# A change to a kernel

A Trainium2 kernel in raw Bass. Each change is traced through the code before it is run; then its result is given, and at the end why.

## The inputs

From the reference program:

~~~python
kernel_name = 'mk_vit_tower_d4_tok_img256_r4_e3ad93'
~~~

The reference program's inputs, by name, type and shape:

~~~text
x: float32 [4, 64, 64, 64]
L0_tok_norm_w: float32 [64]
L0_tok_norm_b: float32 [64]
L0_tok_fc_w: float32 [1, 64]
L0_tok_fc_b: float32 [1]
L0_attn_W_fx: float32 [512, 64]
L0_attn_b_fx: float32 [512]
L0_attn_W_x: float32 [512, 64]
L0_attn_b_x: float32 [512]
L0_attn_W_slice: float32 [64, 64]
L0_attn_b_slice: float32 [64]
L0_attn_temperature: float32 [1, 8, 1, 1]
L0_attn_hy_in_w: float32 [1168, 512]
L0_attn_hy_conv_w: float32 [640, 3]
L0_attn_hy_conv_b: float32 [640]
L0_attn_hy_dt_bias: float32 [8]
L0_attn_hy_A_log: float32 [8]
L0_attn_hy_D: float32 [8]
L0_attn_hy_fcD_w: float32 [8, 512]
L0_attn_hy_norm_w: float32 [512]
L0_attn_hy_out_w: float32 [512, 512]
L0_attn_out_w: float32 [64, 512]
L0_attn_out_b: float32 [64]
L0_ffn_Wr: float32 [64, 8]
L0_ffn_br: float32 [8]
L0_ffn_W1: float32 [8, 64, 128]
L0_ffn_b1: float32 [8, 128]
L0_ffn_W2: float32 [8, 128, 64]
L0_ffn_b2: float32 [8, 64]
L0_ffn_gamma: float32 [64]
L0_ffn_beta: float32 [64]
L1_attn_ln_w: float32 [2, 64]
L1_attn_ln_b: float32 [2, 64]
L1_attn_in_w: float32 [2, 256, 64]
L1_attn_out_w: float32 [2, 64, 128]
L1_attn_conv_w_f: float32 [2, 128, 4]
L1_attn_conv_b_f: float32 [2, 128]
L1_attn_xproj_w_f: float32 [2, 48, 128]
L1_attn_dt_w_f: float32 [2, 128, 16]
L1_attn_dt_b_f: float32 [2, 128]
L1_attn_A_log_f: float32 [2, 128, 16]
L1_attn_Dp_f: float32 [2, 128]
L1_attn_conv_w_r: float32 [2, 128, 4]
L1_attn_conv_b_r: float32 [2, 128]
L1_attn_xproj_w_r: float32 [2, 48, 128]
L1_attn_dt_w_r: float32 [2, 128, 16]
L1_attn_dt_b_r: float32 [2, 128]
L1_attn_A_log_r: float32 [2, 128, 16]
L1_attn_Dp_r: float32 [2, 128]
L1_attn_normf_w: float32 [64]
L1_attn_normf_b: float32 [64]
L1_ffn_attention_mask: float32 [8, 1, 1, 1024]
L1_ffn_wr: float32 [64, 1]
L1_ffn_br: float32 [1]
L1_ffn_w1: float32 [64, 256]
L1_ffn_b1: float32 [256]
L1_ffn_w2: float32 [256, 64]
L1_ffn_b2: float32 [64]
L2_attn_A: float32 [64]
L2_attn_Bv: float32 [64]
L2_attn_C: float32 [64, 48]
L2_attn_M: float32 [48, 8, 1]
L2_attn_M_phi_plus: float32 [24, 64, 64]
L2_attn_M_phi_minus: float32 [24, 64, 64]
L2_ffn_router_w1: float32 [64, 32]
L2_ffn_router_b1: float32 [32]
L2_ffn_router_w2: float32 [32, 6]
L2_ffn_router_b2: float32 [6]
L2_ffn_expert_w1: float32 [6, 64, 64]
L2_ffn_expert_b1: float32 [6, 64]
L2_ffn_expert_w2: float32 [6, 64, 64]
L2_ffn_expert_b2: float32 [6, 64]
L2_ffn_expert_w3: float32 [6, 64, 64]
L2_ffn_expert_b3: float32 [6, 64]
L3_attn_A_diag: float32 [64]
L3_attn_B: float32 [64, 64, 2]
L3_attn_C: float32 [64, 64, 2]
L3_attn_D: float32 [64]
L3_attn_dt: float32 [64]
L3_ffn_Wq_pk: float32 [64, 512]
L3_ffn_pk_keys: float32 [2, 64, 8, 32]
L3_ffn_Wq: float32 [64, 512]
L3_ffn_keys_table: float32 [32768, 64]
L3_ffn_values_table: float32 [32768, 64]
L3_ffn_Wo: float32 [512, 64]
~~~

## The kernel

This version passes the check below. Parts that the changes do not touch are left out, as marked.

~~~python
from contextlib import ExitStack
import numpy as np
import concourse.bass as bass
from concourse import mybir
ALU = mybir.AluOpType
ACT = mybir.ActivationFunctionType
F32 = mybir.dt.float32
I32 = mybir.dt.int32
U32 = mybir.dt.uint32
AX = mybir.AxisListType.X
P = 128
B, D, SEQ = 4, 64, 2048
# ... lines 13 to 15 left out
CH = 512
# ... lines 17 to 19 left out
class Scope:
# ... lines 21 to 26 left out
    def __exit__(self, *e):
        done = self.ctx.__exit__(*e)
        if self.sems and e[0] is None:
# ... lines 30 to 35 left out
    def sb(self, name, shape, dt=F32):
        return self.ctx.enter_context(self.nc.sbuf_tensor(f"{self.name}_{name}", list(shape), dt))
    def ps(self, name, shape, dt=F32):
        return self.ctx.enter_context(self.nc.psum_tensor(f"{self.name}_{name}", list(shape), dt))
    def sem(self, name, pool_dma=False):
        self.sems.append(self.ctx.enter_context(self.nc.semaphore(f"{self.name}_{name}")))
        if pool_dma:
            self.pool_sems.append(self.sems[-1])
        return self.sems[-1]
# ... lines 45 to 48 left out
def norm_turn(nc, name, h, hn, ident, hT=None, ln=None):
    with Scope(nc, name) as s:
# ... lines 51 to 57 left out
        def _(dve):
# ... lines 59 to 70 left out
            for b in range(B):
                t = slice(b * TPB, (b + 1) * TPB)
                dve.wait_ge(rooted, b + 1)
                dve.reciprocal(rstd[:, t], rstd[:, t])
                dve.drain()
                last = dve.tensor_tensor(hn[:, t, :], hn[:, t, :], bc(rstd[:, t], D), ALU.mult)
                if ln is not None:
# ... lines 78 to 83 left out
        def _(act):
# ... lines 85 to 93 left out
            if hT is not None:
                for c in range(NC):
                    act.wait_ge(turns, c + 1)
                    act.activation(hT[0:D, c * CH:(c + 1) * CH], turned[c % 2][:].rearrange("d a p -> d (a p)"),
                                   ACT.Copy).then_inc(copied, 1)
        if hT is not None:
# ... lines 100 to 112 left out
def pack_cols(spec):
    at, n = {}, 0
    for name, rows, cols in spec:
        at[name] = (rows, n, cols)
        n += cols
    return at, n
# ... lines 119 to 121 left out
def select_top(nc, name, score, keep, k, ones, upper, rank=None):
    cols = score.shape[2]
    with Scope(nc, name) as s:
        trial, key, sign, took = (s.sb(n, [P, B], I32) for n in ("trial", "key", "sign", "took"))
        at = s.sb("at", [P, B, cols])
# ... lines 127 to 133 left out
        n_counts, n_ranks = 33, 1 if rank is None else 2
# ... lines 135 to 146 left out
        def _(dve):
            done = [0]
            def count_where(op, values):
                dve.drain()
                dve.tensor_tensor(at[:], score[:], bc(values.bitcast(F32), cols), op)
                dve.drain()
                dve.tensor_reduce(count[:], at[:], AX, ALU.add).then_inc(counted, 1)
# ... lines 154 to 187 left out
            last = dve.tensor_tensor(keep[:], keep[:], at[:], ALU.add)
            if rank is not None:
# ... lines 190 to 227 left out
def image_scores(nc, A, xt, score, ident):
    rows = A["l0_rows"]
    with Scope(nc, "l0i") as s:
# ... lines 231 to 260 left out
        def _(act):
            for k in range(B * G):
                act.wait_ge(turns, k + 1)
                act.activation(xt[:, 8 * k:8 * k + 8, :], turned[k % 2][:], ACT.Copy).then_inc(copied, 1)
# ... lines 265 to 267 left out
        def _(dve):
# ... lines 269 to 291 left out
            dve.reciprocal(var[:], var[:])
# ... lines 293 to 296 left out
HD, GS, HI = 8, 64, 512
NSTATE, HK = 64, 3
CJ = HI // P
# ... lines 300 to 312 left out
def slice_weights(nc, A, h, ident, ones, swT, rawT):
    with Scope(nc, "pw") as s0:
# ... lines 315 to 317 left out
        with Scope(nc, "pf") as s:
# ... lines 319 to 335 left out
            def _(dve):
# ... lines 337 to 339 left out
                dve.reciprocal(temp[:], temp[:])
# ... lines 341 to 346 left out
        with nc.Fori(0, B) as b:
            with Scope(nc, "pb") as u:
# ... lines 349 to 357 left out
                made, lowered, expd, ready = u.sem("made"), u.sem("lowered"), u.sem("expd"), u.sem("ready")
# ... lines 359 to 399 left out
                def _(act):
                    def fetch(c):
# ... lines 402 to 404 left out
                        act.activation(hTt[0:D, c % 2, :], T[:], ACT.Copy).then_inc(fetched, 1)
                    def keep(t):
                        act.wait_ge(flipped, t + 1)
                        act.activation(swT[:, b, :, t * P:(t + 1) * P], X2[t % 2][:], ACT.Copy).then_inc(kept, 1)
                    act.wait_ge(copied, 1)
                    fetch(0)
                    for t in range(TPB):
# ... lines 412 to 414 left out
                        act.activation(sw[:, t % SRING], sw[:, t % SRING], ACT.Exp).then_inc(expd, 1)
# ... lines 416 to 420 left out
                def _(dve):
# ... lines 422 to 429 left out
                    for t in range(TPB):
                        if t + 1 < TPB:
                            lower(t + 1)
                        dve.wait_ge(expd, t + 1)
                        dve.tensor_reduce(tot[:, t % SRING], sw[:, t % SRING], AX, ALU.add)
                        dve.drain()
                        dve.reciprocal(tot[:, t % SRING], tot[:, t % SRING])
# ... lines 437 to 447 left out
def mixer_inputs(nc, A, ident, rawT, xcv, zs, dt_dram, dA_dram):
    with Scope(nc, "qi") as s0:
        uT = s0.sb("uT", [P, CJ, BL])
        with Scope(nc, "qa") as s:
# ... lines 452 to 456 left out
            loaded, made, scaled, turned = (s.sem(n) for n in ("loaded", "made", "scaled", "turned"))
# ... lines 458 to 462 left out
            def _(pe):
                pe.wait_ge(loaded, 16)
                for b in range(B):
                    if b >= 2:
                        pe.wait_ge(scaled, b - 1)
# ... lines 468 to 471 left out
                for b in range(B):
                    pe.wait_ge(scaled, b + 1)
# ... lines 474 to 478 left out
            def _(dve):
                for b in range(B):
# ... lines 481 to 484 left out
                    dve.reciprocal(den[:], den[:])
                    dve.drain()
                    dve.tensor_tensor(us[:, b, :].rearrange("g (h d) -> g h d", h=HD), U[b % 2][:, :, 0:D], bc(den[:], D),
                                      ALU.mult).then_inc(scaled, 1)
# ... lines 489 to 492 left out
        with Scope(nc, "qp") as s:
# ... lines 494 to 518 left out
            def _(pe):
# ... lines 520 to 523 left out
                for g, m in groups:
                    at = HI + (g * P if g <= CJ else HI + NSTATE)
                    for k in range(CJ):
                        last = pe.matmul(X[0:m, g, :], inw[:, k, at:at + m], uT[:, k, :], start=(k == 0),
# ... lines 528 to 535 left out
            def _(act):
                act.wait_ge(loaded, 48)
                act.wait_ge(made, 1)
                act.activation(dt[:], T[:], ACT.Identity, bias=dpar[:, 0:1]).then_inc(mag, 1)
                act.activation(e[:], T[:], ACT.Abs, bias=dpar[:, 0:1]).then_inc(mag, 1)
                act.wait_ge(mag, 2)
                act.activation(e[:], e[:], ACT.Exp, scale=-1.0).then_inc(mag, 1)
                act.wait_ge(mag, 3)
                act.activation(q[:], e[:], ACT.Ln, bias=1.0).then_inc(mag, 1)
# ... lines 545 to 548 left out
                act.activation(dA[:], dt[:], ACT.Exp, scale=dpar[:, 2:3]).then_inc(mag, 1)
                act.wait_ge(zeroed, 1)
                act.wait_ge(made, 2)
                for g, m in groups:
                    act.activation(pad[0:m, g, :, HK - 1:], X[0:m, g, :].rearrange("p (b l) -> p b l", b=B),
                                   ACT.Copy).then_inc(copied, 1)
                act.wait_ge(made, 3)
                act.activation(zs[:], Z[:], ACT.Silu)
                for g, m in groups:
                    act.wait_ge(convd, g + 1)
                    act.activation(xcv[0:m, g], xcv[0:m, g], ACT.Silu, bias=cpar[0:m, g, HK:HK + 1])
            @block.vector
            def _(dve):
# ... lines 562 to 570 left out
                dve.reciprocal(r[:], r[:])
# ... lines 572 to 585 left out
def mixer_scan(nc, A, ident, xcv, zs, dt_dram, dA_dram, ow):
    with Scope(nc, "qs") as s:
# ... lines 588 to 601 left out
        crossed, mixed, mixer, squared = s.sem("crossed"), s.sem("mixed"), s.sem("mixer"), s.sem("squared")
# ... lines 603 to 607 left out
        def _(sp):
# ... lines 609 to 614 left out
            for b in range(B):
                if b >= 2:
                    sp.wait_ge(mixed, b - 1)
                sp.dma_start(dA[:, b % 2], dA_b[b:b + 1].broadcast_to((GS, 2 * HD, GS))).then_inc(decayed[b % 2], 16)
        @block.tensor
        def _(pe):
            pe.wait_ge(params, 80)
            for b in range(B):
# ... lines 623 to 632 left out
                pe.wait_ge(mixed, b + 1)
# ... lines 634 to 656 left out
        def _(act):
            for b in range(B):
# ... lines 659 to 661 left out
                act.activation(ygT[:, :, b * GS:(b + 1) * GS], G1[:], ACT.Copy).then_inc(copied, 1)
        @block.vector
        def _(dve):
            dve.tensor_copy(eye[:], bm(ident[0:GS, 0:GS], HD))
            dve.wait_ge(params, 80)
            for b in range(B):
# ... lines 668 to 693 left out
                dve.tensor_tensor(mt[:, :, 0:GS - 1], mt[:, :, 0:GS - 1], dec[:, 1, :, 1:GS], ALU.add).then_inc(mixed, 1)
# ... lines 695 to 710 left out
                dve.reciprocal(ms[:], ms[:])
# ... lines 712 to 750 left out
def l0_ffn(nc, A, h, ident, ones, upper, dram):
    with Scope(nc, "l0f") as s0:
# ... lines 753 to 762 left out
        with nc.Fori(0, B) as b:
            with Scope(nc, "l0b") as u:
# ... lines 765 to 772 left out
                fetched, mixed, made, active = u.sem("fetched", pool_dma=True), u.sem("mixed"), u.sem("made"), u.sem("active")
# ... lines 774 to 787 left out
                def _(pe):
# ... lines 789 to 802 left out
                    pe.wait_ge(mixed, 1)
# ... lines 804 to 816 left out
                def _(act):
                    def bias(c):
# ... lines 819 to 821 left out
                        act.activation(yT[:, c % 2, :], Y[c % 2][:], ACT.Identity, bias=b2s[:, 0:1]).then_inc(biased, 1)
                    act.wait_ge(fetched, 32 * K0)
                    act.wait_ge(mixed, 1)
                    for k in range(4 * K0):
# ... lines 826 to 828 left out
                        act.activation(hid[:, k % 2, :], X2[k % 2][:], ACT.Gelu,
                                       bias=w2[:, k % K0, D:D + 1]).then_inc(active, 1)
                        if k % K0 == 0 and k >= K0:
                            bias(k // K0 - 1)
                    bias(3)
                @block.vector
                def _(dve):
# ... lines 836 to 843 left out
                    dve.tensor_tensor(w2m[:], w2[:, :, 0:D], bc(mw[:], D), ALU.mult).then_inc(mixed, 1)
# ... lines 845 to 854 left out
def route(nc, A, hT, ones, ident, chosen, rows1, rows2, par):
    with Scope(nc, "l0r") as s:
        wr, br, sel = s.sb("wr", [D, E0]), s.sb("br", [B, E0]), s.sb("sel", [B, B, P])
        mean, p = s.sb("mean", [D, B]), s.sb("p", [B, E0])
        red, scale, pick = s.sb("red", [B, 2]), s.sb("scale", [B, E0]), s.sb("pick", [B, 2 * K0])
# ... lines 860 to 863 left out
        loaded, meaned, made, ready, expd = (s.sem(n) for n in ("loaded", "meaned", "made", "ready", "expd"))
# ... lines 865 to 889 left out
        def _(act):
            for i in range(2):
                act.wait_ge(ready, i + 1)
                act.activation(p[:], p[:], ACT.Exp, accum_out=red[:, 1:2]).then_inc(expd, 1)
            act.wait_ge(ready, 3)
            act.activation(sh[:, 1:2], sh[:, 1:2], ACT.Exp).then_inc(expd, 1)
        @block.vector
        def _(dve):
            def softmax(i):
# ... lines 899 to 902 left out
                dve.wait_ge(expd, i + 1)
                dve.reciprocal(red[:, 1:2], red[:, 1:2])
# ... lines 905 to 914 left out
            dve.tensor_scalar(scale[:], load[:], float(SEQ) / CAPACITY, 1.0, ALU.mult, ALU.max)
            dve.drain()
            dve.reciprocal(scale[:], scale[:])
            dve.drain()
            dve.tensor_tensor(p[:], p[:], scale[:], ALU.mult)
# ... lines 920 to 929 left out
            dve.wait_ge(expd, 3)
            dve.tensor_scalar(red[:, 0:1], sh[:, 1:2], 1.0, None, ALU.add)
            dve.drain()
            dve.reciprocal(pick[:, K0:K0 + 1], red[:, 0:1])
# ... lines 934 to 942 left out
DI, DS, DR, DC, LAYERS = 2 * D, 16, 16, 4, 2
# ... lines 944 to 983 left out
def mamba_layer(nc, A, layer, hh, ident, sel, c_dram):
    PD = DC + 1 + 1 + 1 + DS
    with Scope(nc, f"m{layer}w") as s:
# ... lines 987 to 990 left out
        with Scope(nc, f"m{layer}p") as u:
# ... lines 992 to 1024 left out
            def _(act):
                act.wait_ge(flipped, 1)
                act.activation(inwT[:], turn[:, 0:D], ACT.Copy).then_inc(turned, 1)
# ... lines 1028 to 1041 left out
def mamba_scan(nc, layer, hh, ident, sel, inw, outw, par, negA, xpw, dtw, taps, c_dram):
# ... lines 1043 to 1058 left out
    with Scope(nc, f"m{layer}") as u:
# ... lines 1060 to 1140 left out
        def _(pe):
# ... lines 1142 to 1150 left out
            def convolve(use, r, c, some):
                for i in some:
# ... lines 1153 to 1155 left out
                    at = (2 * pad - i if r else i) + c * CH
                    last = pe.matmul(bank(use), taps[:, r, i, :], hT[:, at:at + CH], start=(i == 0), stop=(i == DC - 1))
# ... lines 1158 to 1225 left out
        def _(act):
# ... lines 1227 to 1231 left out
            def take(use):
                name, q, c = use
                r = q % 2
                if name == "turn":
                    shown(use)
                    act.activation(hT[:, pad + c * CH:pad + (c + 1) * CH], bank(use)[0:D], ACT.Copy).then_inc(x_taken, 1)
                elif name == "conv":
                    shown(use)
                    act.activation(xc[:, r, ch(c)], bank(use), ACT.Identity, bias=par[:, r, DC:DC + 1]).then_inc(x_taken, 1)
                elif name == "list":
# ... lines 1242 to 1245 left out
                    act.activation(listf[:, ch(c)], bank(use), ACT.Copy)
                    act.activation(split[:, r, ch(c)], bank(use), ACT.Copy).then_inc(x_taken, 1)
                elif name == "step":
                    shown(use)
                    act.activation(dt[:, r, ch(c)], bank(use), ACT.Identity, bias=par[:, r, DC + 1:DC + 2])
                    act.activation(dtx[:, r, ch(c)], bank(use), ACT.Abs, bias=par[:, r, DC + 1:DC + 2]).then_inc(x_taken, 1)
                    act.drain()
                    act.activation(dtx[:, r, ch(c)], dtx[:, r, ch(c)], ACT.Exp, scale=-1.0)
                elif name == "one":
# ... lines 1255 to 1259 left out
                    act.activation(bank(use), dtx[:, r, ch(c)], ACT.Identity, bias=1.0).then_inc(x_made, 1)
                elif name == "log":
                    if c == 0:
                        act.wait_ge(x_taken, X_at["one", q, 3] + 1)
                        act.activation(dtx[:, r], dtx[:, r], ACT.Ln, bias=1.0)
                        act.drain()
                    fresh(use)
                    act.activation(bank(use), dtx[:, r, ch(c)], ACT.Copy).then_inc(x_made, 1)
                elif name == "gate":
                    shown(use)
                    act.activation(gate[:, ch(c)], X, ACT.Copy).then_inc(x_taken, 1)
                elif name == "high":
# ... lines 1272 to 1274 left out
                    act.activation(W[:, 1, PE_COLS:], ysum[:, r, PE_COLS:], ACT.Copy).then_inc(x_made, 1)
                else:
                    shown(use)
                    act.activation(hh[:, TPB * q + 8 * c:TPB * q + 8 * c + 8, :],
                                   X.rearrange("p (t d) -> p t d", d=D), ACT.Copy).then_inc(x_taken, 1)
            def round_again(q):
                act.wait_ge(left, q + 1)
                act.activation(split[64:P, q % 2], listf[64:P], ACT.Copy).then_inc(rounded, 1)
# ... lines 1283 to 1285 left out
            def decay(k):
# ... lines 1287 to 1291 left out
                act.activation(dA[:, k % 2], dt[:, q % 2], ACT.Exp,
                               scale=negA[:, q % 2, n:n + 1]).then_inc(decayed, 1)
            def begin(q):
                decay(DS * q)
                if q % 2 == 0:
                    act.activation(ysum[:, q // 2 % 2], xc[:, 0], ACT.Copy,
                                   scale=par[:, 0, DC + 2:DC + 3]).then_inc(direct, 1)
# ... lines 1299 to 1391 left out
def l1_ffn(nc, A, h, ident, ones, upper, dram):
    keep_n = SEQ // 2 - 1
    with Scope(nc, "l1f") as s0:
# ... lines 1395 to 1418 left out
        with nc.Fori(0, B) as b:
            with Scope(nc, "l1b") as u:
# ... lines 1421 to 1453 left out
                def _(act):
                    for k in range(8):
# ... lines 1456 to 1458 left out
                        act.activation(hid[:, k // 2 % 2, k % 2, :], X2[k % 2][:], ACT.Gelu_apprx_tanh,
                                       bias=b1[:, k % 2:k % 2 + 1]).then_inc(active, 1)
# ... lines 1461 to 1471 left out
SK, ST, TAPS = 48, D, 8
# ... lines 1473 to 1477 left out
def l2_attn(nc, A, h, ident, dram):
    with Scope(nc, "l2a") as s0:
# ... lines 1480 to 1483 left out
        with Scope(nc, "l2m") as s:
# ... lines 1485 to 1487 left out
            loaded, scaled, made = s.sem("loaded"), s.sem("scaled"), s.sem("made")
# ... lines 1489 to 1497 left out
            def _(pe):
                pe.wait_ge(scaled, 1)
# ... lines 1500 to 1505 left out
            def _(dve):
# ... lines 1507 to 1514 left out
                dve.tensor_tensor(cb[:, 0, first:first + 1], cb[:, 0, first:first + 1], csum[:, 0:1],
                                  ALU.add).then_inc(scaled, 1)
# ... lines 1517 to 1526 left out
        with nc.Fori(0, B) as b:
            with Scope(nc, "l2r") as u:
# ... lines 1529 to 1558 left out
                def _(act):
                    act.wait_ge(used, HS)
                    for i in range(2):
                        for parity in range(2):
                            last = act.activation(yT[:, i * HALF + parity:(i + 1) * HALF:2],
                                                  Y[parity * D:(parity + 1) * D, i * CH:(i + 1) * CH], ACT.Copy)
                        last.then_inc(woven, 1)
                @block.tensor
                def _(pe):
                    pe.wait_ge(loaded, 64)
                    for q in range(TP):
                        for c in range(2):
                            at = TAPS + 1 - 2 * q + c * SEQ // 2
                            pe.matmul(Y[:, c * CH:(c + 1) * CH], mixer[:, HS + q].rearrange("p a e -> p (a e)"),
                                      late[:, at:at + 2 * CH - 1:2], start=(q == 0), stop=False)
# ... lines 1574 to 1586 left out
def l2_ffn(nc, A, h, ident, dram):
    with Scope(nc, "l2f") as s0:
# ... lines 1589 to 1592 left out
        with nc.Fori(0, B) as b:
            with Scope(nc, "l2b") as u:
# ... lines 1595 to 1612 left out
                ready, expd, iotad = u.sem("ready"), u.sem("expd"), u.sem("iotad")
# ... lines 1614 to 1659 left out
                def _(act):
                    act.activation(hT_c[:], hT_b[:, b], ACT.Copy).then_inc(fetched, 1)
                    act.wait_ge(loaded, 16 * 8)
                    for c in range(4):
                        act.wait_ge(routed, c + 1)
                        act.activation(rh[:, c * CH:(c + 1) * CH], R[:], ACT.Relu, bias=rb1[:, 0:1]).then_inc(relued, 1)
                    act.wait_ge(ready, 1)
                    act.activation(prob[:, :, 0:E2], prob[:, :, 0:E2], ACT.Exp).then_inc(expd, 1)
                    act.wait_ge(diffed, 1)
                    act.activation(sh[:, :, 1], sh[:, :, 1], ACT.Exp).then_inc(weighed, 1)
                    for n in range(24):
# ... lines 1671 to 1674 left out
                        act.activation(a1[:, q, :] if layer == 0 else a2[:, c % 2, q, :], X2[n % 2][:], ACT.Relu,
                                       bias=b12[:, layer, q:q + 1]).then_inc(active, 1)
                @block.vector
                def _(dve):
# ... lines 1679 to 1690 left out
                    dve.wait_ge(expd, 1)
                    dve.tensor_reduce(red[:], p6, AX, ALU.add)
                    dve.drain()
                    dve.reciprocal(red[:], red[:])
# ... lines 1695 to 1708 left out
                    dve.reciprocal(sh[:, :, 0], red[:])
# ... lines 1710 to 1733 left out
def l3_attn(nc, A, h, ident, dram):
    with Scope(nc, "l3x") as s0:
        hn, hT = s0.sb("hn", [P, NT, D]), s0.sb("hT", [D, TOK])
        norm_turn(nc, "l3xn", h, hn, ident, hT)
        with Scope(nc, "l3y") as s:
# ... lines 1739 to 1773 left out
            def _(act):
# ... lines 1775 to 1777 left out
                for c in range(NC):
                    act.wait_ge(made, c + 1)
                    act.activation(u[:, c * CH:(c + 1) * CH], X[c % 2][:], ACT.Copy, scale=DTS).then_inc(driven, 1)
            @block.vector
            def _(dve):
# ... lines 1783 to 1798 left out
                dve.reciprocal(IS, IS)
# ... lines 1800 to 1856 left out
                dve.drain()
                dve.tensor_copy(y2[:, :, 1:BLK], ends[:, v, 1, :, 0:BLK - 1])
                dve.tensor_tensor(z2[:, :, 1:BLK], z2[:, :, 1:BLK], ends[:, v, 0, :, 0:BLK - 1], ALU.add)
                steps(True).then_inc(ran, 1)
                dve.tensor_tensor(prod[:], hn[:], bm(drow[:], NT), ALU.mult)
                dve.drain()
                dve.tensor_tensor(h[:], h[:], prod[:], ALU.add)
                dve.drain()
                for c in range(NT // 8):
                    dve.wait_ge(out, c + 1)
                    dve.tensor_tensor(h[:, 8 * c:8 * c + 8, :], h[:, 8 * c:8 * c + 8, :], Y[:, c % 4],
                                      ALU.add).then_inc(taken, 1)
HEADS, KEYS, TOPK, KV = 8, 64, 16, 2 * D
G2 = 2 * HEADS
GATHERED = (5, 5, 5, 5)
G_HEADS = [(b, n) for b in range(B) for n in range(GATHERED[b])]
D_HEADS = [(b, n) for b in range(B) for n in range(GATHERED[b], HEADS)]
PERIOD, BEFORE = 20, (0, 2, 4, 5, 8, 9, 10, 12, 14, 16, 18, 19)
LAG, UNITS_FROM, PIECES_FROM = 7, 16, 13
QUAD = 4
DQ, GQ = QUAD * len(D_HEADS), QUAD * len(G_HEADS)
QUADS = DQ + GQ
# ... lines 1879 to 1885 stand in the diff
CELLS = WIDE_CELLS + (TOPK - HIGH) * NARROW
APART = 256.0
def l3_ffn(nc, A, h, ident, ones, dram):
    with Scope(nc, "l3f") as s0:
        hT = s0.sb("hT", [P, TOK // 2])
        with Scope(nc, "l3g") as s:
            hn, hT0 = s.sb("hn", [P, NT, D]), s.sb("hT0", [D, TOK])
            norm_turn(nc, "l3n", h, hn, ident, hT0)
            with Scope(nc, "l3d") as u:
                moved = u.sem("moved")
                block = u.ctx.enter_context(nc.Block())
                @block.sync
                def _(sp):
                    for i in range(2):
                        sp.dma_start(hT[i * D:(i + 1) * D], hT0[:, i * TOK // 2:(i + 1) * TOK // 2]).then_inc(moved, 16)
                    sp.wait_ge(moved, 32)
        with Scope(nc, "l3k") as s:
            wsim, iota = s.sb("wsim", [P, G2 * KEYS]), s.sb("iota", [P, TOPK, TOPK], BF16)
            wq, wo = s.sb("wq", [P, HEADS, 2 * D]), s.sb("wo", [P, HEADS, D])
            mask, lanes = s.sb("mask", [P, P]), s.sb("lanes", [P, KEYS, TOPK], I16)
            sel, counts = s.sb("sel", [P, TILES, P], BF16), s.sb("counts", [P, 2, TOPK], BF16)
            push, least = s.sb("push", [P, P], BF16), s.sb("least", [P, 1])
# ... lines 1908 to 1963 left out
def first_piece(s):
    return TILES * DQ * (s - PIECES_FROM) // (QUAD * QUADS)
def pick_order():
    def due(kind, i):
        if kind == "g":
            return UNITS_FROM + QUAD * TOPK * i / COPIES - 10
        return PIECES_FROM + QUAD * QUADS * i / DQ - 9
# ... lines 1971 to 1979 left out
def mix_heads(nc, table, h, hT, ident, ones, wsim, iota, wq, wo, mask, lanes, sel, counts, push, least):
    wsim_h = wsim[:].rearrange("d (p h k) -> d h p k", p=2, h=HEADS)
    picks, attends = pick_order(), attend_order()
    kinds = [attends[n // QUAD] for n in range(QUAD * QUADS)]
    depth = [QUAD * (kinds[n][1] % QUAD) + n % QUAD for n in range(QUAD * QUADS)]
    chunk0 = [0]
    for i in depth:
        chunk0.append(chunk0[-1] + i // 4 + 1)
    def quad_of(kind, g):
        return gather_quad(g) if kind == "g" else dense_quad(g)
    def tile_at(s):
        n = s - QUAD * LAG
        return n if 0 <= n < QUAD * QUADS else None
    def pick_at(s):
        return (s // QUAD, s % QUAD) if 0 <= s < QUAD * QUADS else (None, None)
# ... lines 1995 to 2005 left out
    def made_at(s):
        n = tile_at(s + 2)
        return kinds[n] if n is not None and n % QUAD == 0 else None
    def wide(s):
        return any(n is not None and depth[n] >= 3 * QUAD for n in (tile_at(s), tile_at(s + 1)))
# ... lines 2011 to 2018 left out
    def extras(s):
# ... lines 2020 to 2023 left out
        if dense_picked(s, 5) is not None:
# ... lines 2025 to 2028 left out
        if dense_picked(s, 7) is not None:
            uses.append(("inverse", dense_picked(s, 7)))
        return uses
    def chunks(s):
        return depth[tile_at(s)] // 4 + 1 if tile_at(s) is not None else 0
    def turns(s):
        return max(chunks(s), len(pieces(s)), len(extras(s)))
    T_uses = [("sim", 0)]
    for s in range(STEPS):
        for c in range(turns(s)):
            if c < chunks(s):
                T_uses.append(("flip", tile_at(s), c))
            T_uses += extras(s)[c:c + 1]
    T_at = {use: n for n, use in enumerate(T_uses)}
    with Scope(nc, "l3m") as u:
        sim, rest = u.sb("sim", [P, 2, QUAD, 2, KEYS]), u.sb("rest", [P, 2, KEYS])
        best, where = u.sb("best", [P, QUAD, 2, TOPK]), u.sb("where", [P, QUAD, 2, TOPK], U32)
        whereb, partb = u.sb("whereb", [P, 2, QUAD, TOPK], BF16), u.sb("partb", [P, 2, QUAD, TOPK], BF16)
        pair, pair2 = u.sb("pair", [P, CELLS]), u.sb("pair2", [P, CELLS])
        hot, code = u.sb("hot", [P, 2 * KEYS * TOPK], BF16), u.sb("code", [P, 2, TOPK], I16)
        final, pos = u.sb("final", [P, 2, QUAD, TOPK]), u.sb("pos", [P, QUAD, TOPK], U32)
        part, side = u.sb("part", [P, 2, QUAD, TOPK], U32), u.sb("side", [P, 2, QUAD, TOPK])
        rowf, row = u.sb("rowf", [P, QUAD, TOPK]), u.sb("row", [P, RING, QUAD, TOPK], U32)
        low, total, inv = u.sb("low", [P, 2, QUAD]), u.sb("total", [P, 2, QUAD]), u.sb("inv", [P, QUAD])
        weight, unused = u.sb("weight", [P, RING, QUAD, TOPK]), u.sb("unused", [P, QUAD, TOPK])
        got, spread = u.sb("got", [P, GOT, TOPK, KV]), u.sb("spread", [P, 2, KV, TOPK])
        kv = u.sb("kv", [P, 3, QUAD, KV])
        kvT = {k: u.sb(f"kvT_{k}", [KV, SEQ]) for k in "gd"}
# ... lines 2057 to 2063 stand in the diff
        mid, tail = u.sb("mid", [P, 2, CH], BF16), u.sb("tail", [P, 2, CH], BF16)
        diag, invT = u.sb("diag", [P, QUAD, P]), u.sb("invT", [P, 2, CH])
        V, W, stage = u.sb("V", [P, CH], BF16), u.sb("W", [P, CH]), u.sb("stage", [KV, CH])
        S, T = u.ps("S", [P, SEQ]), u.ps("T", [P, CH])
        O, DX, acc = u.ps("O", [P, CH]), u.ps("DX", [P, CH]), u.ps("acc", [P, CH])
        picked, found, weighed = u.sem("picked"), u.sem("found"), u.sem("weighed")
# ... lines 2070 to 2075 stand in the diff
        grown, blended = u.sem("grown"), u.sem("blended")
        staged, placed = u.sem("staged"), u.sem("placed")
        tabled = [u.sem(f"tabled{i}") for i in range(4)]
        gathered = [[u.sem(f"gathered{b}{v}", pool_dma=True) for v in range(GOT)] for b in range(B)]
        block = u.ctx.enter_context(nc.Block())
        UNITS = QUAD * GQ
        PER_B = UNITS // B
        def arrived(unit):
            return gathered[unit // PER_B][unit % GOT], 16 * TOPK * (unit % PER_B // GOT + 1)
        def copies_done(unit, rows):
            return (unit * TOPK + rows) // FREED
        def key_rows(kind, c):
            return D if c in ((1, 3) if kind == "g" else (1, 2)) else 0
        def table_load(d):
            return 3 * (d // QUAD) + (0, 1, 1, 2)[d % QUAD]
        def cols(kind, g):
            b, n, c = quad_of(kind, g)
            lo = b % 2 * SEQ + c * CH
            return b // 2 * D, n, c, lo
        @block.sync
        def _(sp):
            for d in range(DQ):
# ... lines 2098 to 2109 left out
        def _(pool):
            for unit in range(UNITS):
                if unit % QUAD == 0:
                    pool.wait_ge(found, unit // QUAD + 1)
                for j in range(TOPK):
                    if unit >= GOT and j % FREED == 0:
                        pool.wait_ge(parted, copies_done(unit - GOT, j + FREED))
                    pool.indirect_dma_start(got[:, unit % GOT, j, :], None, table,
                                            bass.IndirectOffsetOnAxis(
                                                ap=row[:, unit // QUAD % RING, unit % QUAD, j:j + 1], axis=0)
                                            ).then_inc(arrived(unit)[0], 16)
            for unit in range(UNITS - GOT, UNITS):
                pool.wait_ge(*arrived(unit))
        @block.tensor
        def _(pe):
# ... lines 2125 to 2146 left out
            def make_vo(kind, g):
# ... lines 2148 to 2152 left out
                for t in range(QUAD):
                    at = c * CH + t * P
                    last = pe.matmul(T[:, t * D:(t + 1) * D], kvT[kind][v:v + D, at:at + P], wo[v:v + D, n, :],
                                     start=True, stop=True)
                last.then_inc(t_made, 1)
            def scores(n, behind):
                kind, g = kinds[n]
                i, slot = depth[n], n // QUAD % 2
                t = n % QUAD
                if n:
                    pe.wait_ge(expd, n)
                if i >= 3 * QUAD and behind:
                    pe.wait_ge(grown, behind)
                pe.wait_ge(t_taken, T_at["vo", kind, g] + 1)
                for c in range(i // 4 + 1):
                    hi, k = min((i + 1) * P, (c + 1) * CH), key_rows(kind, c)
                    last = pe.matmul(S[:, c * CH:hi], qT[k:k + D, slot, t * P:(t + 1) * P],
                                     kvT[kind][k:k + D, c * CH:hi], start=True, stop=True)
                last.then_inc(scored, 1)
            def flip(n, c):
                fresh_T("flip", n, c)
                for a in range(4 * c, min(4 * c + 4, depth[n] + 1)):
                    last = pe.transpose(T[:, (a % 4) * P:(a % 4 + 1) * P], prob[:, a * P:(a + 1) * P], ident[:])
                last.then_inc(t_made, 1)
            def mixing(n, c):
# ... lines 2178 to 2186 stand in the diff
            def bank(k):
                return S[:, 3 * CH:] if k in second else DX[:]
            def level(k):
                if k % TILES == 0:
                    pe.wait_ge(taild, k // TILES + 1)
                if k:
                    pe.wait_ge(grown, k - 1 if other(k) else k)
                pe.matmul(bank(k), sel[:, k % TILES, :], ranksT[:, k // TILES % 2, :],
                          start=True, stop=True).then_inc(levelled, 1)
            def cross(k):
                pe.wait_ge(lifted, k + 1)
                for i, x in enumerate((high, mid, tail)):
                    pe.matmul(bank(k), sel[:, k % TILES, :], x[:, k // TILES % 2, :], start=(i == 0), stop=False)
                pe.matmul(bank(k), push[:], V[:], start=False, stop=True).then_inc(crossed, 1)
            def blend(k):
                tile = k % TILES
                if tile % 8 == 0:
                    pe.wait_ge(tabled[tile // 8], 32 * (table_load(k // TILES) + 1))
                if tile == 0 and k:
                    pe.wait_ge(staged, k // TILES)
                pe.wait_ge(grown, k + 1)
                pe.matmul(acc[:], values[:, tile, :], W[:], start=(tile == 0),
# ... lines 2209 to 2240 left out
            for s in range(STEPS):
                n, nxt = tile_at(s), tile_at(s + 1)
# ... lines 2243 to 2247 left out
                if nxt is not None:
                    scores(nxt, max((k + 1 for k in second if k < first_piece(s)), default=0))
                if n is not None:
                    pe.wait_ge(expd, n + 1)
# ... lines 2252 to 2268 left out
        def _(act):
            def next_T(*use):
                act.wait_ge(t_made, T_at[use] + 1)
            def take_similar(p):
# ... lines 2273 to 2275 left out
                act.activation(sim[:, p % 2], T[:].rearrange("p (t s k) -> p t s k", t=QUAD, s=2),
                               ACT.Copy).then_inc(t_taken, 1)
            def weigh(p):
                kind, g = picks[p]
                act.wait_ge(picked, p + 1)
                for t in range(QUAD):
                    out = weight[:, g % RING, t, :] if kind == "g" else unused[:, t, :]
                    last = act.activation(out, final[:, p % 2, t, :], ACT.Exp, bias=low[:, p % 2, t:t + 1],
                                          accum_out=total[:, p % 2, t:t + 1])
                last.then_inc(weighed, 1)
            def part_up(some):
                for k in some:
# ... lines 2288 to 2291 left out
                        if unit >= 2:
                            act.wait_ge(summed, unit - 1)
                        act.wait_ge(*arrived(unit))
                    copy = act.activation(spread[:, unit % 2, :, j], got[:, unit % GOT, j, :], ACT.Copy,
                                          scale=weight[:, g % RING, t, j:j + 1])
                    if j % FREED == FREED - 1:
                        copy.then_inc(parted, 1)
            def take_q(kind, g, slot):
                c = g % QUAD
                next_T("q", kind, g)
                act.activation(qT[:, slot, :], T[:], ACT.Copy, scale=float(D) ** -0.5).then_inc(t_taken, 1)
                if kind == "d":
                    act.wait_ge(staged, g + 1)
                    act.activation(kvT["d"][:, c * CH:(c + 1) * CH], stage[:], ACT.Copy).then_inc(placed, 1)
            def take_kv(kind, g):
                c = g % QUAD
                next_T("kv", kind, g)
                act.activation(kvT["g"][:, c * CH:(c + 1) * CH], T[:], ACT.Copy).then_inc(t_taken, 1)
            def take_vo(kind, g):
                c = g % QUAD
                next_T("vo", kind, g)
                act.activation(vo[kind][:, 4 * c:4 * c + 4, :], T[:, 0:QUAD * D].rearrange("p (t d) -> p t d", d=D),
# ... lines 2314 to 2324 stand in the diff
                if k >= 2:
# ... lines 2326 to 2331 stand in the diff
            def grow(k):
                act.wait_ge(crossed, k + 1)
                act.activation(W[:], S[:, 3 * CH:] if k in second else DX[:], ACT.Exp).then_inc(grown, 1)
            def take_ranks(d):
                next_T("ranks", d)
                act.activation(ranksT[:, d % 2, :], T[:], ACT.Copy).then_inc(t_taken, 1)
            def take_centred(d):
                next_T("centred", d)
                if d:
                    act.wait_ge(taild, d)
                act.activation(shown[:], T[:], ACT.Copy).then_inc(t_taken, 1)
                act.drain()
                act.activation(high[:, d % 2, :], shown[:], ACT.Copy).then_inc(highd, 1)
            def round_left(d):
                act.wait_ge(leftd, d + 1)
                act.activation(mid[:, d % 2, :], shown[:], ACT.Copy).then_inc(midd, 1)
                act.wait_ge(inverted, d + 1)
                for t in range(QUAD):
                    last = act.activation(diag[:, t, :], ident[:], ACT.Copy, scale=inv[:, t:t + 1])
                last.then_inc(diagd, 1)
            def take_inverse(d):
                next_T("inverse", d)
                if d >= 2:
                    act.wait_ge(staged, d - 1)
                act.activation(invT[:, d % 2, :], T[:], ACT.Copy).then_inc(t_taken, 1)
            def take_extra(use, slot):
                if use[0] == "sim":
                    take_similar(use[1])
                elif use[0] == "q":
                    take_q(*use[1:], slot)
                elif use[0] == "kv":
                    take_kv(*use[1:])
                elif use[0] == "vo":
                    take_vo(*use[1:])
                elif use[0] == "ranks":
                    take_ranks(use[1])
                elif use[0] == "centred":
                    take_centred(use[1])
                else:
                    take_inverse(use[1])
            take_similar(0)
            for s in range(STEPS):
                n, todo = tile_at(s), pieces(s)
                mine = list(copies(s))
                share = -(-max(len(mine) - 1, 0) // (3 * turns(s))) if turns(s) else len(mine)
                def some_up(mine=mine, share=share):
                    part_up(mine[:share])
                    del mine[:share]
# ... lines 2380 to 2385 stand in the diff
                    attend(coming)
                for c in range(turns(s)):
                    if c < chunks(s):
                        take_flip(n, c)
                    some_up()
                    if c < len(todo):
                        grow(todo[c])
                    some_up()
                    ahead = c + 1 < len(todo) and other(todo[c + 1])
                    if ahead:
                        lift(todo[c + 1])
                    if coming is not None and c == turns(s) - 1:
                        attend(coming)
                    for use in extras(s)[c:c + 1]:
                        take_extra(use, (s + 2 - QUAD * LAG) // QUAD % 2)
                    some_up()
                    if c + 1 < len(todo) and not ahead:
                        lift(todo[c + 1])
                part_up(mine)
                p, t = pick_at(s - 1)
                if t == QUAD - 1:
                    weigh(p)
                if dense_picked(s, 6) is not None:
# ... lines 2409 to 2414 left out
        def _(dve):
# ... lines 2416 to 2451 left out
            def rank(t, half):
# ... lines 2453 to 2456 left out
                if half == 0:
# ... lines 2458 to 2460 left out
                    with nc.allow_low_precision(reason="counts of at most 16 are whole in bfloat16"):
# ... lines 2462 to 2475 left out
            def decode(g, slot, half):
# ... lines 2477 to 2510 left out
                dve.tensor_scalar(row[:, g % RING], rowf[:], float(n * KEYS * KEYS), None, ALU.add).then_inc(found, 1)
# ... lines 2512 to 2518 left out
            def share(p):
                kind, g = picks[p]
                dve.wait_ge(weighed, p + 1)
                if kind == "d":
                    if g:
                        dve.wait_ge(diagd, g)
                    dve.reciprocal(inv[:], total[:, p % 2, :]).then_inc(inverted, 1)
                    return
                dve.reciprocal(total[:, p % 2, :], total[:, p % 2, :])
                dve.drain()
                dve.tensor_tensor(weight[:, g % RING], weight[:, g % RING], bc(total[:, p % 2, :], TOPK),
                                  ALU.mult).then_inc(shared, 1)
            def sum_up(unit):
                g, t = unit // QUAD, unit % QUAD
                if t == 0 and g >= 3:
                    dve.wait_ge(t_made, T_at["kv", "g", g - 3] + 1)
                dve.wait_ge(parted, copies_done(unit, TOPK))
                out = kv[:, g % 3, t, :].rearrange("p (s d) -> p s d", s=2)
                dve.tensor_reduce(out[:, ::-1, :] if g % 2 else out, spread[:, unit % 2].rearrange(
                    "p (s d) j -> p s d j", s=2), AX, ALU.add).then_inc(summed, 1)
            def peak(n):
                dve.wait_ge(scored, n + 1)
                i = depth[n]
                at = S[:, i * P:(i + 1) * P]
                dve.tensor_tensor(at, at, mask[:], ALU.add)
                dve.drain()
                if n >= 2:
                    dve.wait_ge(expd, n - 1)
                dve.tensor_reduce(nmax[:, n % 2:n % 2 + 1], S[:, 0:(i + 1) * P], AX, ALU.max,
                                  negate=True).then_inc(peaked, 1)
# ... lines 2549 to 2558 stand in the diff
                if g:
                    dve.wait_ge(placed, g)
                dve.wait_ge(t_taken, T_at["inverse", g] + 1)
                dve.tensor_tensor(stage[:], acc[:], invT[:, g % 2, :], ALU.mult).then_inc(staged, 1)
            for s in range(STEPS):
                n = tile_at(s)
                todo = pieces(s)
                done = [(i, k // TILES - 1) for i, k in enumerate(todo) if k and k % TILES == 0]
                if not todo and pieces(s - 1):
                    done = [(0, DQ - 1)]
                when, held = done[0] if done else (None, None)
                if n is not None:
# ... lines 2571 to 2577 stand in the diff
                kind, g = picks[p] if p is not None else (None, None)
                if kind:
                    dve.drain()
                    if t == 0:
                        dve.wait_ge(t_taken, T_at["sim", p] + 1)
                    top(t, p % 2)
                if when == 1:
                    store(held)
                if kind:
                    top_pairs(kind, t, p % 2)
                d = dense_picked(s, 6)
                if d is not None:
                    dve.wait_ge(highd, d + 1)
                    dve.tensor_tensor(shown[:], shown[:], high[:, d % 2, :], ALU.subtract).then_inc(leftd, 1)
                d = dense_picked(s, 7)
                if d is not None:
                    dve.wait_ge(midd, d + 1)
                    dve.tensor_tensor(tail[:, d % 2, :], shown[:], mid[:, d % 2, :], ALU.subtract).then_inc(taild, 1)
                past, end = pick_at(s - 2)
                if end == QUAD - 1:
                    share(past)
                if kind == "d":
                    if t == 0 and g:
                        dve.wait_ge(t_made, T_at["ranks", g - 1] + 1)
                    rank(t, 0)
                elif kind and t == QUAD - 1:
                    dve.drain()
                    decode(g, p % 2, 0)
                if when is not None and when >= 2:
                    store(held)
                unit = unit_summed(s)
                if unit is not None:
                    sum_up(unit)
                if kind == "d":
                    rank(t, 1)
                    if t == QUAD - 1:
                        dve.drain()
# ... lines 2615 to 2620 stand in the diff
        block = s.ctx.enter_context(nc.Block())
        @block.gpsimd
        def _(pool):
            pool.memset(ones[:], 1.0)
            pool.drain()
            pool.memset(ident[:], 0.0).then_inc(filled, 1)
            pool.wait_ge(filled, 1)
            pool.memset(upper[:], 1.0).then_inc(filled, 1)
            pool.wait_ge(filled, 2)
            pool.affine_select(out=ident[:], in_=ident[:], compare_op=ALU.not_equal, fill=1.0, base=0,
                               pattern=[[-1, P]], channel_multiplier=1)
            pool.affine_select(out=upper[:], in_=upper[:], compare_op=ALU.is_ge, fill=0.0, base=0,
                               pattern=[[1, P]], channel_multiplier=-1)
def store_stream(nc, h, out):
    with Scope(nc, "store") as s:
        stored = s.sem("stored")
        block = s.ctx.enter_context(nc.Block())
        @block.sync
        def _(sp):
            sp.dma_start(out.rearrange("(t p) d -> p t d", p=P), h[:]).then_inc(stored, 16)
            sp.wait_ge(stored, 16)
def tower(nc, A, out):
# ... lines 2643 to 2740 left out
~~~

## The check

Each version is built for the chip and then run in the instruction-level simulator with its race detector on. The run must end, and the outputs must be finite and agree with the reference within bounds. A version can fail by a data race, a semaphore race, a deadlock, NaN or inf, wrong values, a read of memory that it has not written, or a refusal by the build. The simulator fills memory that was never written with NaN and refuses most reads of bytes that still belong to an earlier tile.

## Change 1, to the kernel above

~~~diff
--- before.py
+++ after.py
@@ -1879,7 +1879,7 @@
 STEPS = QUAD * (QUADS + LAG) + 1
 TILES = KEYS * KEYS // P
 COPIES = TOPK * GQ // QUADS
-GOT, RING, FREED = 4, 5, 1
+GOT, RING, FREED, LATER = 4, 5, 1, 3
 ABSENT = float(TOPK)
 HIGH, NARROW = 4, 4
 WIDE_CELLS = HIGH * TOPK
@@ -2057,7 +2057,8 @@
         vo = {k: u.sb(f"vo_{k}", [P, TPB, D]) for k in "gd"}
         qT = u.sb("qT", [P, 2, CH])
         prob, probT = u.sb("prob", [P, SEQ]), u.sb("probT", [P, 2, CH])
-        nmax, psum, pinv = u.sb("nmax", [P, 2]), u.sb("psum", [P, 2]), u.sb("pinv", [P, 2])
+        nmax, psum, pinv = u.sb("nmax", [P, 2]), u.sb("psum", [P, LATER]), u.sb("pinv", [P, 2])
+        told = u.sb("told", [P, LATER, D])
         values, centred = u.sb("values", [P, TILES, KV]), u.sb("centred", [P, QUAD, 2, KEYS])
         ranks, shown = u.sb("ranks", [P, QUAD, 2, KEYS]), u.sb("shown", [P, CH])
         ranksT, high = u.sb("ranksT", [P, 2, CH], BF16), u.sb("high", [P, 2, CH], BF16)
@@ -2070,6 +2071,7 @@
         shared, parted, summed = u.sem("shared"), u.sem("parted"), u.sem("summed")
         t_made, t_taken = u.sem("t_made"), u.sem("t_taken")
         scored, peaked, expd, mixed, scaled = (u.sem(n) for n in ("scored", "peaked", "expd", "mixed", "scaled"))
+        o_taken = u.sem("o_taken")
         ranked, highd, leftd = u.sem("ranked"), u.sem("highd"), u.sem("leftd")
         midd, taild, diagd, inverted = u.sem("midd"), u.sem("taild"), u.sem("diagd"), u.sem("inverted")
         levelled, lifted, crossed = u.sem("levelled"), u.sem("lifted"), u.sem("crossed")
@@ -2178,9 +2180,9 @@
                 kind, g = kinds[n]
                 pe.wait_ge(t_taken, T_at["flip", n, c] + 1)
                 if n >= 1 and c == 0:
-                    pe.wait_ge(scaled, n)
+                    pe.wait_ge(o_taken, n)
                 for a in range(4 * c, min(4 * c + 4, depth[n] + 1)):
-                    last = pe.matmul(O[:, n % 2 * D:(n % 2 + 1) * D],
+                    last = pe.matmul(O[:, 0:D],
                                      probT[:, (chunk0[n] + c) % 2, (a % 4) * P:(a % 4 + 1) * P], vo[kind][:, a, :],
                                      start=(a == 0), stop=(a == depth[n]))
                 last.then_inc(mixed, 1)
@@ -2314,11 +2316,11 @@
                                ACT.Copy).then_inc(t_taken, 1)
             def attend(n):
                 act.wait_ge(peaked, n + 1)
-                if n >= 2:
-                    act.wait_ge(scaled, n - 1)
+                if n >= LATER:
+                    act.wait_ge(scaled, n - LATER + 1)
                 to = (depth[n] + 1) * P
                 act.activation(prob[:, 0:to], S[:, 0:to], ACT.Exp,
-                               bias=nmax[:, n % 2:n % 2 + 1], accum_out=psum[:, n % 2:n % 2 + 1]).then_inc(expd, 1)
+                               bias=nmax[:, n % 2:n % 2 + 1], accum_out=psum[:, n % LATER:n % LATER + 1]).then_inc(expd, 1)
             def take_flip(n, c):
                 k = chunk0[n] + c
                 next_T("flip", n, c)
@@ -2326,6 +2328,9 @@
                     act.wait_ge(mixed, k - 1)
                 to = (min(4 * c + 4, depth[n] + 1) - 4 * c) * P
                 act.activation(probT[:, k % 2, 0:to], T[:, 0:to], ACT.Copy).then_inc(t_taken, 1)
+            def take_O(n):
+                act.wait_ge(mixed, chunk0[n + 1])
+                act.activation(told[:, n % LATER, :], O[:, 0:D], ACT.Copy).then_inc(o_taken, 1)
             def lift(k):
                 act.wait_ge(levelled, k + 1)
                 act.activation(V[:], S[:, 3 * CH:] if k in second else DX[:], ACT.Relu, bias=least[:], scale=1.0).then_inc(lifted, 1)
@@ -2380,6 +2385,8 @@
                 coming = tile_at(s + 1)
                 if todo:
                     lift(todo[0])
+                if tile_at(s - 1) is not None:
+                    take_O(tile_at(s - 1))
                 part_up(mine[:1])
                 del mine[:1]
                 if coming is not None and turns(s) == 0:
@@ -2549,10 +2556,10 @@
             def scale(n):
                 at = quad_of(*kinds[n])[0] * TPB + depth[n]
                 dve.wait_ge(expd, n + 1)
-                dve.reciprocal(pinv[:, n % 2:n % 2 + 1], psum[:, n % 2:n % 2 + 1])
-                dve.drain()
-                dve.wait_ge(mixed, chunk0[n + 1])
-                dve.scalar_tensor_tensor(h[:, at, :], O[:, n % 2 * D:(n % 2 + 1) * D], pinv[:, n % 2:n % 2 + 1],
+                dve.reciprocal(pinv[:, n % 2:n % 2 + 1], psum[:, n % LATER:n % LATER + 1])
+                dve.drain()
+                dve.wait_ge(o_taken, n + 1)
+                dve.scalar_tensor_tensor(h[:, at, :], told[:, n % LATER, :], pinv[:, n % 2:n % 2 + 1],
                                          h[:, at, :], ALU.mult, ALU.add).then_inc(scaled, 1)
             def store(g):
                 dve.wait_ge(blended, TILES * (g + 1))
@@ -2571,7 +2578,7 @@
                     peak(n)
                 if when == 0:
                     store(held)
-                before = tile_at(s - 1)
+                before = tile_at(s - 2)
                 if before is not None:
                     scale(before)
                 p, t = pick_at(s)
@@ -2615,6 +2622,7 @@
                         centre(g, p % 2)
                 elif kind and t == QUAD - 1:
                     decode(g, p % 2, 1)
+            scale(QUAD * QUADS - 1)
 def constants(nc, ident, ones, upper):
     with Scope(nc, "const") as s:
         filled = s.sem("filled")
~~~

### Trace

1. The hunks, in order.
- Constants: `LATER = 3` joins GOT, RING and FREED.
- SBUF: `psum` grows from [P, 2] to [P, 3]; new `told` is [P, 3, 64] fp32.
- Semaphore `o_taken` is new.
- `mixing`: waits on `o_taken` instead of `scaled`; output is always `O[:, 0:D]`.
- `attend`: waits `scaled >= n - 2` from n = 3 on; `accum_out` goes to `psum` slot n % 3.
- New ScalarE `take_O(n)`: waits on `mixed`, copies O to `told[n % 3]`, increments `o_taken`.
- ScalarE loop: `take_O(tile_at(s - 1))` after the first `lift`.
- `scale`: reads `psum` and `told` at n % 3, waits on `o_taken`.
- VectorE loop: scales `tile_at(s - 2)`, and `scale(QUAD * QUADS - 1)` follows the loop.

2. Counts. G_HEADS has 20 entries and D_HEADS 12, so GQ = 80, DQ = 48, QUADS = 128. There are 512 tiles and STEPS = 4 * 135 + 1 = 541. Tile n has step n + 28. `take_O(n)` runs at ScalarE step n + 29: tile 0 at 29, tile 511 at 540, the last step. `scale(n)` runs at VectorE step n + 30: tile 0 at 30, tile 510 at 540, and tile 511 after the loop. Each tile is taken once and scaled once.

3. O bank. Can `mixing(n, 0)` overwrite O before it is copied? It waits `o_taken >= n`, met only when `take_O(n - 1)` completes. Can `take_O(n)` read too early? It waits `mixed >= chunk0[n + 1]`, and `mixed` rises once per chunk, so this is the last chunk of tile n. For n = 0 that is depth 0, one chunk, `mixed >= 1`. For n = 511 the index is 512 and `chunk0` has 513 entries. The Trainium skill's PSUM page says a TensorE write and a ScalarE read in one bank and quadrant collide. These two waits alternate them, and VectorE no longer touches O. Using one half for every tile is safe because of these two waits, and `start=(a == 0)` opens one group at a time.

4. `told` slots. `take_O(3)` rewrites slot 0, read by `scale(0)`. ScalarE step 30 runs `attend(3)`, which waits `scaled >= 1`, so `scale(0)` is complete; `take_O(3)` comes at step 32. In general `attend(n)` waits `scaled >= n - 2`, which covers `scale(n - 3)`, two steps before `take_O(n)`. The read in `scale(n)` waits `o_taken >= n + 1`. Both directions close, and the write always precedes the first read.

5. `psum` slots. `attend(n)` writes n % 3 after `scaled >= n - 2`; the previous reader is the `reciprocal` of `scale(n - 3)`, ahead of the increment and separated by a drain. Tiles 0, 1 and 2 use fresh slots. `scale(n)` waits `expd >= n + 1`.

6. `nmax` still has two slots while `scale` lags further. `peak(n)` waits `expd >= n - 1`, so `attend(n - 2)` has finished its bias read. `scale` never uses `nmax`. `pinv` stays at n % 2 but belongs to VectorE alone: its write in `scale(n)` follows the read in `scale(n - 2)`, with `scale(n - 1)` and its drain between them. After the loop, `scale(510)` uses slot 0 and `scale(511)` slot 1, with a drain between reciprocal and use.

7. Did a weakened wait protect something else? The old `mixing` wait implied that `scale(n - 1)` at VectorE step n + 28 was done. TensorE still waits `expd >= n + 1` before its flips. That needs `attend(n)`, which needs `peak(n)`, the opening of VectorE step n + 28. All VectorE work of earlier steps stays ordered. What drops out is `scale(n - 1)`, `scale(n - 2)`, which now runs in VectorE step n + 28 behind `peak(n)`, and a `store` with `when == 0`; `blend` carries its own `staged` wait, and the printed TensorE lines never read `h`. For `attend(n)`, the old `scaled >= n - 1` meant `scale(n - 2)`, then at VectorE step n + 27 and ahead of `peak(n)`; now `scale(n - 3)` is the one at that step. `prob` is guarded separately: every `take_flip(n - 1, c)` waited on `t_made` before `attend(n)`.

8. Deadlock over the new ScalarE wait. At step s = n + 28, `take_O(n - 1)` waits for mixing of n - 1. That needs `take_flip(n - 1, c)` at ScalarE step s - 1, and `o_taken >= n - 1` from `take_O(n - 2)` at step s - 1. Both precede it on ScalarE's queue. The TensorE body that places `mixing` is left out. If the last chunk is issued in TensorE step s - 1, it needs only ScalarE step s - 1. If it slid behind `scores(n + 1)`, that one needs `attend(n)`, again ScalarE step s - 1. A `flip(n, 0)` in front waits only for the earlier T use. No printed line closes a cycle.

9. Deadlock through VectorE. `attend(n)` at ScalarE step n + 27 needs `peak(n)` at VectorE step n + 28, so all of VectorE step n + 27 must finish, including `scale(n - 3)`. That waits for `take_O(n - 3)` at ScalarE step n + 26, earlier on that queue. Middle trip, n = 200: `attend(200)` at step 227 needs `scale(197)`, which needs `take_O(197)` at step 226. The weakened `scaled` wait is implied by `peak(n)`. At the end, `scale(511)` needs `take_O(511)` at ScalarE step 540, where no tile is coming and nothing later is needed.

10. Semaphores. `o_taken` is incremented only by ScalarE, once per tile, to 512, and is made through `u.sem` like the others. `scaled` and `mixed` keep one incrementing engine each.

11. Operands. The copy is PSUM to SBUF in fp32 on ScalarE, legal. `scalar_tensor_tensor` now has `told` and `h` as SBUF inputs and `pinv` as scalar, all from partition 0, so the VectorE page's different-quadrant hang cannot arise. Tile n updates `h` row `b * TPB + depth`; consecutive tiles differ in n % 4, and each later scale has a drain before its update.

12. Space, bytes per partition.
- `l3m` up to `unused`: sim 4096, rest 512, best and where 1024, whereb and partb 512, pairs 896, hot 4096, code 64, final/pos/part/side/rowf 2048, row and weight 2560, unused 256, small 80: 16144.
- got 32768, spread 16384, kv 6144, kvT 16384, vo 8192, qT 4096, prob 8192, probT 4096, small 24, values 16384: 112664.
- centred, ranks and shown 6144, ranksT and high 4096, mid and tail 4096, diag 2048, invT 4096, V 1024, W 2048, stage 2048: 25600.
- `l3m` total 154408. `l3k` as printed: 4096 + 512 + 4096 + 2048 + 512 + 2048 + 8192 + 64 + 256 + 4 = 21828. `hT` and `h`: 32768.
- Three [P, P] constants, taken as fp32: 1536. Sum 210540.
The change adds 768 + 4, giving 211312. The SBUF page leaves about 208 KiB, about 212,800. That leaves about 1,500 bytes, close but enough; other outer allocations are in left-out lines.

13. Weighing. No printed line gives a race, a cycle or a wrong slot. The riskiest new access is ScalarE's write of `told[n % 3]` against VectorE's late read, closed by `act.wait_ge(scaled, n - LATER + 1)` in `attend(n)`. The O bank handover is closed by `pe.wait_ge(o_taken, n)`. What remains is the thin SBUF margin and the unprinted TensorE order. The forecast is that the version passes.

Verdict before the run: it passes the check (chance of passing: 88 in 100).

### Result

The version passed the check. It also gave the right result on a Trainium2 chip.

## Why change 1 passed

A near version failed with a data race:

~~~text
PsumBankConflict: PSUM bank conflict (core 0): DVE READ(l3m_O) and the earlier PE WRITE(l3m_O) both use PSUM bank 5, partitions 0-31, and nothing orders them: the earlier instruction is PE instruction #5612 and engine DVE is only synchronized with PE instructions through #5603.
Prior Instruction I-40861 :  PE Matmult out=[dt.float32@l3m_O_set+64:[[512, 128], [1, 64]]] in=[dt.float32@l3m_vo_d_set+64:[[1024, 128], [1, 64]], dt.float32@l3m_probT_set+640:[[1024, 128], [1, 128]]] start_tensor_calc=False stop_tensor_calc=True tile_size=(128, 128) tile_position=(0, 0)  update:S[l3m_mixed]++1
[cut]
~~~

From that version to this one (the hunks that bear on the fault; 3 others are left out):

~~~diff
--- before.py
+++ after.py
@@ -2071,4 +2072,5 @@
         t_made, t_taken = u.sem("t_made"), u.sem("t_taken")
         scored, peaked, expd, mixed, scaled = (u.sem(n) for n in ("scored", "peaked", "expd", "mixed", "scaled"))
+        o_taken = u.sem("o_taken")
         ranked, highd, leftd = u.sem("ranked"), u.sem("highd"), u.sem("leftd")
         midd, taild, diagd, inverted = u.sem("midd"), u.sem("taild"), u.sem("diagd"), u.sem("inverted")
@@ -2178,8 +2180,8 @@
                 kind, g = kinds[n]
                 pe.wait_ge(t_taken, T_at["flip", n, c] + 1)
-                if n >= 2 and c == 0:
-                    pe.wait_ge(scaled, n - 1)
+                if n >= 1 and c == 0:
+                    pe.wait_ge(o_taken, n)
                 for a in range(4 * c, min(4 * c + 4, depth[n] + 1)):
-                    last = pe.matmul(O[:, n % 2 * D:(n % 2 + 1) * D],
+                    last = pe.matmul(O[:, 0:D],
                                      probT[:, (chunk0[n] + c) % 2, (a % 4) * P:(a % 4 + 1) * P], vo[kind][:, a, :],
                                      start=(a == 0), stop=(a == depth[n]))
@@ -2327,4 +2329,7 @@
                 to = (min(4 * c + 4, depth[n] + 1) - 4 * c) * P
                 act.activation(probT[:, k % 2, 0:to], T[:, 0:to], ACT.Copy).then_inc(t_taken, 1)
+            def take_O(n):
+                act.wait_ge(mixed, chunk0[n + 1])
+                act.activation(told[:, n % LATER, :], O[:, 0:D], ACT.Copy).then_inc(o_taken, 1)
             def lift(k):
                 act.wait_ge(levelled, k + 1)
@@ -2381,4 +2386,6 @@
                 if todo:
                     lift(todo[0])
+                if tile_at(s - 1) is not None:
+                    take_O(tile_at(s - 1))
                 part_up(mine[:1])
                 del mine[:1]
@@ -2550,8 +2557,8 @@
                 at = quad_of(*kinds[n])[0] * TPB + depth[n]
                 dve.wait_ge(expd, n + 1)
-                dve.reciprocal(pinv[:, n % 2:n % 2 + 1], psum[:, n % 3:n % 3 + 1])
-                dve.drain()
-                dve.wait_ge(mixed, chunk0[n + 1])
-                dve.scalar_tensor_tensor(h[:, at, :], O[:, n % 2 * D:(n % 2 + 1) * D], pinv[:, n % 2:n % 2 + 1],
+                dve.reciprocal(pinv[:, n % 2:n % 2 + 1], psum[:, n % LATER:n % LATER + 1])
+                dve.drain()
+                dve.wait_ge(o_taken, n + 1)
+                dve.scalar_tensor_tensor(h[:, at, :], told[:, n % LATER, :], pinv[:, n % 2:n % 2 + 1],
                                          h[:, at, :], ALU.mult, ALU.add).then_inc(scaled, 1)
             def store(g):
~~~

The PSUM page requires guarding by bank and quadrant, not by address: a TensorE write and a VectorE read of one bank collide even at disjoint columns. The easiest break is the handover of `O` between tiles.

The near version put tiles in two halves of `O`, both in bank 5. Its `mixing(n, 0)` waited only for `scaled >= n - 1`, so `scale(n - 2)` was done but `scale(n - 1)` need not be. `scale(n - 1)` itself waits for `mixed` up to its own tile, which does not hold back the next tile's matmuls.

The message fits: PE #5612 writes `l3m_O_set+64`, the odd half, with `stop_tensor_calc=True`, while DVE is synchronized only through #5603. The vo offset of 64 makes it `a = 1`, so a tile of depth 1. The DVE read is likely the `scale` of the preceding tile, in the even half. The kernel before the change had `pe.wait_ge(scaled, n)`, which ordered every such read.

Here the reader of `O` is ScalarE alone. `take_O(n)` waits `mixed >= chunk0[n + 1]`, and the next tile's first matmul waits `pe.wait_ge(o_taken, n)`, so writer and reader alternate. VectorE reads `told`, whose three slots are protected by `act.wait_ge(scaled, n - LATER + 1)`.

The trace in hindsight. The forecast was right. Step 3 decided it: `o_taken >= n` before the next tile's matmuls, and `mixed >= chunk0[n + 1]` before the copy, close the bank in both directions. Step 4 closed the `told` slots. One clause of step 6 is false, without effect on the verdict: `scale(510)` runs at step 540, the last step inside the loop as step 2 says, and only `scale(511)` comes after the loop. The recount gives the same 512 tiles, 541 steps, steps 30 and 32 for `attend(3)` and `take_O(3)`, and 211312 bytes against about 208 KiB. Step 8 rested on the left-out placement of `mixing` in the TensorE loop, and step 12 on left-out outer allocations and on the assumed fp32 constants. The pass shows that the kernel fits and that no cycle arises. The separate run on a Trainium2 chip also gave the right result.

To carry over. When the reader of a PSUM result is moved a step later, check that the next matmul into the same bank still waits for that reader, even where the two use different columns; the writer's own completion semaphore orders only one direction.
